# A change to a kernel

A Trainium2 kernel in raw Bass. Each change is traced through the code before it is run; then its result is given, and at the end why.

## The inputs

From the reference program:

~~~python
kernel_name = 'mk_vit_tower_cls_d1_tok_img1024_r4_2d10aa'
~~~

The reference program's inputs, by name, type and shape:

~~~text
x: float32 [8, 256, 64, 2]
cls_tok: float32 [1, 1, 256]
L0_tok_log_dt: float32 [256]
L0_tok_inv_A_real: float32 [256, 64]
L0_tok_A_imag: float32 [256, 64]
L0_tok_B_ri: float32 [256, 64, 2]
L0_attn_W_kqv: float32 [768, 256]
L0_attn_W_proj: float32 [256, 256]
L0_attn_q_norm_w: float32 [16]
L0_attn_k_norm_w: float32 [16]
L0_ffn_ln1_g: float32 [256]
L0_ffn_ln1_b: float32 [256]
L0_ffn_ln2_g: float32 [256]
L0_ffn_ln2_b: float32 [256]
L0_ffn_wq: float32 [256, 256]
L0_ffn_bq: float32 [256]
L0_ffn_wk: float32 [256, 256]
L0_ffn_bk: float32 [256]
L0_ffn_wv: float32 [256, 256]
L0_ffn_bv: float32 [256]
L0_ffn_wo: float32 [256, 256]
L0_ffn_bo: float32 [256]
L0_ffn_gate_w: float32 [256, 8]
L0_ffn_gate_b: float32 [8]
L0_ffn_w1: float32 [8, 256, 1024]
L0_ffn_b1: float32 [8, 1024]
L0_ffn_w2: float32 [8, 1024, 256]
L0_ffn_b2: float32 [8, 256]
~~~

## The kernel

This version passes the check below. Parts that the changes do not touch are left out, as marked.

~~~python
from contextlib import ExitStack
import numpy as np
import concourse.bass as bass
from concourse import mybir
F32 = mybir.dt.float32
BF16 = mybir.dt.bfloat16
I32 = mybir.dt.int32
U32 = mybir.dt.uint32
ALU = mybir.AluOpType
ACT = mybir.ActivationFunctionType
AX = mybir.AxisListType.X
P = 128
B = 8
SEQ = 256
T = SEQ + 1
C = 256
HEADS = 16
D = C // HEADS
NS = 64
KC = C // P
TILES = 2 + B * SEQ // P
PARTS = 6
KS = PARTS * D
GROUPS = HEADS // 4
E = 8
F = 1024
FC = F // P
SLOT_TILES = 24
SLOTS = SLOT_TILES * P
ROW = 2 * C + 1
NEG = -1.0e30
NO_ROW = 1 << 20
AB, AA = 64, 4
CH = 4
HC = 32
def constants():
# ... lines 37 to 55 left out
    cols["prefer"] = np.tile(E - np.arange(E), (P, TILES))
    cols["full"] = np.tile(P * np.arange(TILES - 1), (P, E))
    cols["tile_no"] = np.tile(np.repeat(np.arange(SLOT_TILES), E), (P, 1))
# ... lines 59 to 86 left out
def after(eng, semaphore, value):
    if not (isinstance(value, int) and value <= 0):
        eng.wait_ge(semaphore, value)
def col(x, n=1):
    return slice(x, x + n) if isinstance(x, int) else bass.ds(x, n)
def over(ap, axis, n):
    v = ap.unsqueeze(axis)
    shape = list(v.shape)
    shape[axis] = n
    return v.broadcast_to(shape)
class Layer:
    def __init__(self, name, causal):
        self.name, self.causal = name, causal
        self.s_front, self.s_out = (1, 5) if causal else (7, 1)
        self.s_norm = 1 if causal else 4
        self.s_square, self.s_high = (6, 11) if causal else (20, 10)
def bass_vit_tower(nc, A, out, at, atb, n_table, n_tableb):
    ctx = ExitStack()
    with ctx:
        def sb(name, shape, dt=F32, where=None):
            return (where or ctx).enter_context(nc.sbuf_tensor(name, shape, dt))
        def sem(name):
            return ctx.enter_context(nc.semaphore(name))
        psT = ctx.enter_context(nc.psum_tensor("psT", [P, 4, 512], F32))
        bank4 = ctx.enter_context(nc.psum_tensor("bank4", [P, 512], F32))
        bank5 = ctx.enter_context(nc.psum_tensor("bank5", [P, 512], F32))
        bank6 = ctx.enter_context(nc.psum_tensor("bank6", [P, 512], F32))
        bank7 = ctx.enter_context(nc.psum_tensor("bank7", [P, 512], F32))
        x_seq = nc.dram_tensor("x_seq", [B, SEQ, C], F32, kind="Internal").ap()
        v_cls = [nc.dram_tensor(f"v_cls{n}", [B, C], F32, kind="Internal").ap() for n in range(2)]
        x_sorted = nc.dram_tensor("x_sorted", [SLOTS, ROW], F32, kind="Internal").ap()
# ... lines 118 to 122 left out
        def tab(name, parts=P):
            o, n = at[name]
            return table[0:parts, o:o + n]
# ... lines 126 to 144 left out
        tableb = sb("tableb", [P, n_tableb], BF16, att)
        def tabb(name, parts=P):
            o, n = atb[name]
            return tableb[0:parts, o:o + n]
        identb = tabb("identb")
# ... lines 150 to 152 left out
        QT = [sb(f"QT{n}", [KS, HEADS, T], BF16, att) for n in range(2)]
        KT = [sb(f"KT{n}", [KS, HEADS, T], BF16, att) for n in range(2)]
        QTc = sb("QTc", [KS, HEADS, B], BF16, att)
        KTc = sb("KTc", [KS, HEADS, B], BF16, att)
        QZ = sb("QZ", [KS, HEADS, 31], BF16, att)
        KZ = sb("KZ", [KS, HEADS, 31], BF16, att)
        VA = [sb(f"VA{n}", [P, 2, HEADS, 32], F32, att) for n in range(2)]
        VC = sb("VC", [HEADS, B, D], F32, att)
        VB = sb("VB", [P, HEADS, 32], F32, att)
# ... lines 162 to 178 left out
        NM = sb("NM", [P, 2, HEADS], F32, att)
        NR = sb("NR", [P, 2, HEADS], F32, att)
        MS = sb("MS", [P, 2, 3, 32], BF16, att)
        NMC = sb("NMC", [HEADS, 1], F32, att)
        NRC = sb("NRC", [HEADS, 1], F32, att)
        MC = sb("MC", [HEADS, 1], BF16, att)
        M3 = [sb(f"M3{n}", [KS, T], BF16, att) for n in range(2)]
        EC = sb("EC", [P, T], F32, att)
        NPT = 8
        PT = [sb(f"PT{n}", [P, 2, T], F32, att) for n in range(NPT)]
        OT = sb("OT", [P, GROUPS, T], F32, att)
        OTc = sb("OTc", [P, GROUPS, B], F32, att)
        RZ = sb("RZ", [P, HEADS], F32, att)
        ON = sb("ON", [P, 2, C], F32, att)
        ONT = sb("ONT", [P, 4, P], F32, att)
# ... lines 194 to 240 left out
        for name, causal in (("a", True), ("b", False)):
            L = Layer(name, causal)
# ... lines 243 to 248 left out
            L.qt = sem(name + "_qt"); L.cls = sem(name + "_cls"); L.col0 = sem(name + "_col0")
            L.sq_ps = sem(name + "_sq_ps")
            L.mx = sem(name + "_mx"); L.ms = sem(name + "_ms"); L.scq_ps = sem(name + "_scq_ps")
            L.mc = sem(name + "_mc"); L.m3_ps = sem(name + "_m3_ps"); L.m3 = sem(name + "_m3")
            L.sck_ps = sem(name + "_sck_ps"); L.ec = sem(name + "_ec"); L.vb = sem(name + "_vb")
            L.st_ps = sem(name + "_st_ps"); L.exp = sem(name + "_exp"); L.pv = sem(name + "_pv")
            L.ot_raw = sem(name + "_ot_raw"); L.to_ps = sem(name + "_to_ps"); L.on = sem(name + "_on")
            L.onT_ps = sem(name + "_onT_ps"); L.onT = sem(name + "_onT"); L.otc = sem(name + "_otc")
# ... lines 257 to 274 left out
        passed = sem("passed")
        def settle(eng):
            eng.sem_inc(passed, 1)
        block = ctx.enter_context(nc.Block())
        @block.sync
        def _(sp):
# ... lines 281 to 286 left out
            sp.wait_ge(pad_stored, 16 * SLOT_TILES)
            sp.dma_start(rows_i[:, :, 2 * C:ROW], A["out_row"].unsqueeze(2), allow_slow_non_contiguous=True).then_inc(in_cls, 16)
            sp.dma_start(rows[0:B, 0, C:2 * C], A["cls"]).then_inc(in_cls, 16)
            for e in range(E):
# ... lines 291 to 314 left out
            L = layers[1]
# ... lines 316 to 322 left out
                sp.dma_start(w1b[:, e, :], A["w1"][e, P:C, :]).then_inc(in_w1, 16)
            for e in range(E):
                sp.dma_start(w2[:, e, :, :], A["w2"][e].rearrange("(k p) f -> p k f", p=P)).then_inc(in_w2, 16)
            sp.wait_ge(sorted_out, 16 * (TILES - 1))
            for n in range(2):
                sp.dma_start(xst[n][:, :], x_sorted[n * P:(n + 1) * P, :]).then_inc(m_x[n], 16)
            with sp.Fori(1, SLOT_TILES // 2) as m:
                for n in range(2):
                    sp.wait_ge(m_out[n], 16 * m)
                    sp.dma_start(xst[n][:, :], x_sorted[bass.ds((2 * m + n) * P, P), :]).then_inc(m_x[n], 16)
        def bank(n):
            return {4: bank4, 5: bank5, 6: bank6, 7: bank7}[n]
        def tile_x(c, j):
            return rows[:, col(2 * c + j), C:2 * C].rearrange("p o f -> p (o f)")
        def tile_n(c, j):
            return rows[:, col(2 * c + j), 0:C].rearrange("p o f -> p (o f)")
        def q_from(L, i):
            return 1 + i * P if L.causal else 0
        def pe_turn_tokens(pe, L, c):
            pe.wait_ge(L.hn if L.causal else L.hb, 2 * c + 2)
            for j in range(2):
                for k in range(KC):
                    mm = pe.transpose(bank7[:, (2 * j + k) * P:(2 * j + k + 1) * P], hn[:, j, k * P:(k + 1) * P], ident)
            mm.then_inc(L.hnT_ps, 1)
        def pe_keys_queries(pe, L, c, j):
            if j == 0:
                pe.wait_ge(L.hnT, c + 1)
            else:
                pe.wait_ge(L.qk, 2 * c + 1)
            for k in range(KC):
                mm = pe.matmul(bank7[:, :], hnT[:, 2 * j + k, :], wqkv[:, k, 0:2 * C], start=(k == 0), stop=(k == KC - 1))
            mm.then_inc(L.kq_ps, 1)
        def pe_v(pe, L, c):
            for j in range(2):
                for k in range(KC):
                    mm = pe.matmul(bank7[:, j * C:(j + 1) * C], hnT[:, 2 * j + k, :], wqkv[:, k, 2 * C:3 * C],
                                   start=(k == 0), stop=(k == KC - 1), skip_group_check=True)
            mm.then_inc(L.v_ps, 1)
        def pe_stacks(pe, L, c, steps=range(4)):
            for s in steps:
                j, h0 = s // 2, 8 * (s % 2)
                for q, (st, ps, out_sem, used) in enumerate(((KSt, bank5, L.kt_ps, L.kt), (QSt, bank6, L.qt_ps, L.qt))):
                    if s == 0:
                        pe.wait_ge(L.rest, 8 * c + 6 + 2 * q)
                        after(pe, used, 4 * c)
                    else:
                        pe.wait_ge(used, 4 * c + s)
                    pv = ps[:, :].bitcast(BF16)
                    for n in range(8):
                        mm = pe.transpose(pv[0:KS, n * P:(n + 1) * P],
                                          st[:, j, h0 + n, :, :].rearrange("p a d -> p (a d)"), identb)
                    mm.then_inc(out_sem, 1)
        def pe_scores(pe, L, c, buf, h):
            if h == 0:
                pe.wait_ge(L.kt, 4 * c + 4)
                pe.wait_ge(L.qt, 4 * c + 4)
                pe.wait_ge(L.col0, 3 * c)
            for j in range(2):
                if h:
                    pe.wait_ge(L.mx, 32 * (c - 1) + 2 * (h - 1) + j + 1)
                n = 1 + (j + 1) * P if L.causal else T
                ps = bank(5 + j)
                mm = pe.matmul(ps[:, 0:n], QT[buf][:, h, 1 + j * P:1 + (j + 1) * P], KT[buf][:, h, 0:n],
                               start=True, stop=not L.causal, skip_group_check=True)
                if L.causal:
                    mm = pe.matmul(ps[:, 1 + j * P:1 + (j + 1) * P], identb, tabb("mask_q"),
                                   start=False, stop=True, skip_group_check=True)
                mm.then_inc(L.sq_ps, 1)
        def pe_class_queries(pe, L, c, buf):
            pe.wait_ge(L.mx, 32 * c)
            n = 1 if L.causal else T
            for h in range(HEADS):
                mm = pe.matmul(bank5[0:HEADS, 0:n], QZ[:, h, HEADS - 1 - h:2 * HEADS - 1 - h], KT[buf][:, h, 0:n],
                               start=(h == 0), stop=(h == HEADS - 1))
            mm.then_inc(L.scq_ps, 1)
        def pe_turn_maxima(pe, L, c):
            pe.wait_ge(L.ms, 4 * c)
            pv = bank6[:, :].bitcast(BF16)
            for j in range(2):
                mm = pe.transpose(pv[0:KS, j * P:(j + 1) * P], MS[:, j, :, :].rearrange("p a h -> p (a h)"), identb)
            mm.then_inc(L.m3_ps, 1)
        def pe_class_keys(pe, L, c, buf):
            pe.wait_ge(L.m3, c)
            pe.wait_ge(L.mc, 6 * c)
            pe.wait_ge(L.vb, 2 * c)
            for h in range(HEADS):
                pe.matmul(bank7[0:HEADS, 0:T], KZ[:, h, HEADS - 1 - h:2 * HEADS - 1 - h], QT[buf][:, h, :],
                          start=(h == 0), stop=False)
            pe.matmul(bank7[0:HEADS, 0:T], tabb("selc", KS), M3[buf][:, :], start=False, stop=True).then_inc(L.sck_ps, 1)
        def pe_scores_t(pe, L, c, buf, h):
            n = HEADS * (c - 1) + h
            after(pe, L.exp, n - 1)
            for i in range(2):
                ps = psT[:, 2 * (h % 2) + i, :]
                q0 = q_from(L, i)
                pe.matmul(ps[:, q0:T], KT[buf][:, h, 1 + i * P:1 + (i + 1) * P], QT[buf][:, h, q0:T],
                          start=True, stop=False, skip_group_check=True)
                if L.causal:
                    pe.matmul(ps[:, 1 + i * P:1 + (i + 1) * P], identb, tabb("mask_k"),
                              start=False, stop=False, skip_group_check=True)
                mm = pe.matmul(ps[:, q0:T], tabb("sel", KS)[:, h * P:(h + 1) * P], M3[buf][:, q0:T],
                               start=False, stop=True, skip_group_check=True)
            mm.then_inc(L.st_ps, 1)
        def pe_values(pe, L, c, buf, g):
            if g == 0:
                pe.wait_ge(L.ec, c)
                pe.wait_ge(L.va, c + 1)
            after(pe, L.ot_raw, GROUPS * (c - 1) + g)
            pe.matmul(bank4[:, 0:T], VB[:, 4 * g:4 * g + 4, :].rearrange("p h d -> p (h d)"), EC[:, :],
                      start=True, stop=False, skip_group_check=True)
            pe.wait_ge(L.exp, HEADS * (c - 1) + 4 * g + 4)
            for i in range(2):
                q0 = q_from(L, i)
                for k in range(4):
                    h = 4 * g + k
                    mm = pe.matmul(bank4[32 * k:32 * k + 32, q0:T], VA[buf][:, i, h, :], PT[h % NPT][:, i, q0:T],
                                   start=False, stop=(i == 1), skip_group_check=True)
            mm.then_inc(L.pv, 1)
        def pe_turn_out(pe, L, c, j):
            if j == 0:
                pe.wait_ge(L.ot_raw, GROUPS * c)
            else:
                pe.wait_ge(L.on, 4 * (c - 1) + 2)
            for g in range(GROUPS):
                mm = pe.transpose(bank7[:, g * P:(g + 1) * P], OT[:, g, 1 + j * P:1 + (j + 1) * P], ident)
            mm.then_inc(L.to_ps, 1)
        def pe_turn_on(pe, L, c):
            pe.wait_ge(L.on, 4 * c)
            for j in range(2):
                for k in range(KC):
                    mm = pe.transpose(bank7[:, (2 * j + k) * P:(2 * j + k + 1) * P], ON[:, j, k * P:(k + 1) * P], ident)
            mm.then_inc(L.onT_ps, 1)
        def pe_project(pe, L, c):
            pe.wait_ge(L.onT, c)
            for j in range(2):
                for k in range(KC):
                    mm = pe.matmul(bank7[:, j * C:(j + 1) * C], ONT[:, 2 * j + k, :], wout[:, k, :],
                                   start=(k == 0), stop=(k == KC - 1), skip_group_check=True)
            mm.then_inc(L.pj_ps, 1)
        def pe_front(pe, L, c):
            after(pe, L.v, c)
            pe_turn_tokens(pe, L, c)
            pe_keys_queries(pe, L, c, 0)
            pe_keys_queries(pe, L, c, 1)
            pe.wait_ge(L.qk, 2 * c + 2)
            pe_v(pe, L, c)
            if c == 0:
                pe_stacks(pe, L, c)
        def pe_round(pe, L, k, buf, value=True, score=True, front=True, back=True):
            if value:
                pe.wait_ge(L.v, min(k + 2, B + 1) if isinstance(k, int) else k + 2)
# ... lines 474 to 519 left out
        def score_heads(h):
            return range(max(h - 4, 0) * 8 // 5 if h < 14 else HEADS, min(max(h - 3, 0) * 8 // 5, HEADS))
        def rounds(eng, L, one):
            one(eng, L, 0, 0, value=False, back=False)
            one(eng, L, 1, 1, back=False)
            with eng.Fori(0, 2) as m:
                one(eng, L, 2 * m + 2, 0)
                one(eng, L, 2 * m + 3, 1)
            one(eng, L, 6, 0)
            one(eng, L, 7, 1, front=False)
            one(eng, L, 8, 0, front=False, score=False)
            one(eng, L, 9, 1, front=False, score=False, value=False)
# ... lines 532 to 551 left out
        def pe_routing(pe):
# ... lines 553 to 568 left out
            flat = oh[:, :, :].rearrange("p t e -> p (t e)")
            pe.matmul(bank5[:, 0:TILES * E], tab("before"), flat, start=True, stop=True)
            pe.matmul(bank6[:, 0:TILES * E], tab("ones"), flat, start=True, stop=True).then_inc(r_cnt_ps, 1)
        def pe_experts(pe):
            pe.wait_ge(r_ex, 1)
# ... lines 574 to 576 left out
            with pe.Fori(0, SLOT_TILES // 2) as m:
                for n in range(2):
# ... lines 579 to 585 left out
                    for f in range(2):
                        for k in range(KC):
                            mm = pe.matmul(psT[:, f, :], xT[n][:, k, :],
                                           (w1a, w1b)[k][:, bass.ds(e, 1), f * 512:(f + 1) * 512].rearrange("p o f -> p (o f)"),
                                           start=(k == 0), stop=(k == KC - 1))
                        mm.then_inc(m_mid_ps, 1)
                    pe.wait_ge(m_mid, 2 * s + 2)
                    for k in range(FC):
                        mm = pe.transpose(psT[:, 2 + k // 4, (k % 4) * P:(k % 4 + 1) * P], mid[:, k * P:(k + 1) * P], ident)
                        if k % 4 == 3:
                            mm.then_inc(m_midT_ps, 1)
                    for k in range(FC):
                        pe.wait_ge(m_midT, FC * s + k + 1)
                        mm = pe.matmul(bank4[:, 0:C], midT[:, k, :],
                                       w2[:, bass.ds(e, 1), k, :].rearrange("p o f -> p (o f)"),
                                       start=(k == 0), stop=(k == FC - 1))
                    mm.then_inc(m_y_ps, 1)
                    pe.wait_ge(m_yb, s + 1)
        def heads_of(y, kq):
            return y[:, :, kq * C:(kq + 1) * C].rearrange("p j (h d) -> p j h d", d=D)
        def act_tokens(act, L, c):
            act.wait_ge(L.hnT_ps, c + 1)
            act.activation(hnT[:, :, :].rearrange("p k q -> p (k q)"), bank7[:, :], ACT.Copy).then_inc(L.hnT, 1)
        def act_keys_queries(act, L, c, j):
            if L.causal:
                act.wait_ge(L.kq_ps, 2 * c + j + 1)
                if j == 0:
                    after(act, L.turn, 14 * c)
                act.activation(qk[:, j, :], bank7[:, :], ACT.Copy).then_inc(L.qk, 1)
        def act_v(act, L, c):
            if L.causal:
                act.wait_ge(L.v_ps, c + 1)
                after(act, L.va, c)
                if isinstance(c, int) and c == 1:
                    act.wait_ge(L.v_out, 16)
                act.activation(vt[:, :, :].rearrange("p j f -> p (j f)"), bank7[:, :], ACT.Copy).then_inc(L.v, 1)
        def act_square(act, L, c):
            if L.causal:
                act.wait_ge(L.turn, 14 * c + 3)
                act.activation(yb[:, :, :], ya[:, :, :], ACT.Square).then_inc(L.root, 1)
        def act_root(act, L, c):
            if L.causal:
                act.wait_ge(L.turn, 14 * c + 5)
                act.activation(root0[:, :], msq[:, :], ACT.Ln).then_inc(L.root, 1)
                act.wait_ge(L.root, 3 * c + 2)
                act.activation(root0[:, :], root0[:, :], ACT.Exp, scale=-0.5).then_inc(L.root, 1)
        def act_high(act, L, c, kq):
            if kq == 0:
                act.wait_ge(L.turn if L.causal else L.qk, 14 * c + 14 if L.causal else 2 * c + 2)
                after(act, L.kt_ps, 4 * c)
                after(act, L.qt_ps, 4 * c)
            st = (KSt, QSt)[kq]
            act.activation(st[:, :, :, 0, :], heads_of(ya if L.causal else qk, kq), ACT.Copy).then_inc(L.parts, 1)
        def act_mid(act, L, c, kq):
            st = (KSt, QSt)[kq]
            act.wait_ge(L.rest, 8 * c + kq + 1)
            act.activation(st[:, :, :, 3 if kq == 0 else 1, :], heads_of(yb, kq), ACT.Copy).then_inc(L.parts, 1)
        def act_stacks(act, L, c, buf, steps=range(4)):
            for s in steps:
                j, h0 = s // 2, 8 * (s % 2)
                act.wait_ge(L.kt_ps, 4 * c + s + 1)
                if s == 0:
                    after(act, L.st_ps, HEADS * (c - 2))
                    if isinstance(c, int) and c == 2:
                        act.wait_ge(L.cls, 2)
                act.activation(KT[buf][:, h0:h0 + 8, 1 + j * P:1 + (j + 1) * P],
                               bank5[:, :].bitcast(BF16)[0:KS, :].rearrange("p (h q) -> p h q", q=P),
                               ACT.Copy).then_inc(L.kt, 1)
        def act_maxima(act, L, c, buf):
            act.wait_ge(L.m3_ps, c)
            after(act, L.st_ps, HEADS * (c - 2))
            act.activation(M3[buf][:, 1:T], bank6[:, :].bitcast(BF16)[0:KS, 0:SEQ], ACT.Copy).then_inc(L.m3, 1)
        def act_exp(act, L, c, h):
            n = HEADS * (c - 1) + h
            act.wait_ge(L.st_ps, n + 1)
            after(act, L.pv, GROUPS * (c - 1) + h // 4 - NPT // 4 + 1)
            if L.causal:
                for i in range(2):
                    q0 = q_from(L, i)
                    e = act.activation(PT[h % NPT][:, i, q0:T], psT[:, 2 * (h % 2) + i, q0:T], ACT.Exp)
            else:
                e = act.activation(PT[h % NPT][:, :, :], psT[:, 2 * (h % 2):2 * (h % 2) + 2, 0:T], ACT.Exp)
            e.then_inc(L.exp, 1)
        def act_out(act, L, c, g):
            act.wait_ge(L.pv, GROUPS * (c - 1) + g + 1)
            after(act, L.to_ps, 2 * (c - 1))
            after(act, L.otc, c - 1)
            act.activation(OT[:, g, :], bank4[:, 0:T], ACT.Copy).then_inc(L.ot_raw, 1)
        def act_onT(act, L, c):
            act.wait_ge(L.onT_ps, c)
            act.activation(ONT[:, :, :].rearrange("p k q -> p (k q)"), bank7[:, :], ACT.Copy).then_inc(L.onT, 1)
        def act_front(act, L, c):
            act_tokens(act, L, c)
            act_keys_queries(act, L, c, 0)
            act_keys_queries(act, L, c, 1)
            act_v(act, L, c)
            act_square(act, L, c)
            act_root(act, L, c)
# ... lines 684 to 687 left out
            if c == 0:
                act_stacks(act, L, c, 0)
        def act_round(act, L, k, buf, value=True, score=True, front=True, back=True):
            if value:
                act.wait_ge(L.sck_ps, k)
                after(act, L.pv, GROUPS * (k - 1))
                act.activation(EC[0:HEADS, :], bank7[0:HEADS, 0:T], ACT.Exp).then_inc(L.ec, 1)
            for h in range(HEADS):
                if value:
# ... lines 697 to 722 left out
        def act_attention(act, L):
            for c in range(2):
                act_front(act, L, c)
            rounds(act, L, act_round)
            act.wait_ge(L.onT_ps, B + 1)
            act.activation(ONT[:, 0:KC, 0:B], bank7[:, 0:KC * B].rearrange("p (k b) -> p k b", b=B), ACT.Copy).then_inc(L.onT, 1)
        def tok_steps():
            yield "g0", 0, 0
            yield "g1", 0, 6
            yield "g2", 0, 7
            for k in range(6):
                yield "h", 1 << k, k
        def tok_operands(q, kind, width, k):
            def pick(ap):
                return ap.rearrange("p (j q g) -> p j q g", j=4, q=4)[:, :, q, :]
            G, H = (gre[q % 2], gim[q % 2]), (hre[q % 2], him[q % 2])
            if kind == "g0":
                x = tuple(cin[:, n, :, :].rearrange("p c (j q g) -> p q c j g", j=4, q=4)[:, q] for n in range(2))
                y = tuple(over(pick(zin[:, 3 + n, :]), 1, B) for n in range(2))
                o = tuple(g[:, :, 0, :].rearrange("p (j g) c -> p c j g", j=4) for g in G)
                return x, y, o, lambda t: t[:, 0:B * HC].rearrange("p (c j g) -> p c j g", c=B, j=4)
            zz = lambda n: pick(zn[:, k, :] if n == 2 else zp[:, n, k, :])
            if kind in ("g1", "g2"):
                w = B if kind == "g1" else 2 * B
                def rows_of(t, lo):
                    return t[:, :, :, :].rearrange("p (j g) a c -> p j g (a c)", j=4)[:, :, :, lo:lo + w]
                x = tuple(rows_of(g, 0) for g in G)
                y = tuple(over(zz(n), 3, w) for n in range(2))
                o = tuple(rows_of(g, w) for g in G)
            else:
                w = width
                def rows_of(t, lo):
                    return t[:, :, :].rearrange("p (j g) b -> p j g b", j=4)[:, :, :, lo:lo + w]
                x = tuple(rows_of(h, 0) for h in H)
                y = tuple(over(zz(n), 3, w) for n in (0, 2))
                o = tuple(rows_of(h, w) for h in H)
            return x, y, o, lambda t: t[:, 0:HC * w].rearrange("p (j g b) -> p j g b", j=4, g=8)
        def dve_norm_stats(dve, c, x, stat, mv, s_stat, s_mv):
            settle(dve)
            for j in range(2):
                dve.bn_stats(stat[:, j, :], x(j)).then_inc(s_stat, 1)
            dve.wait_ge(s_stat, 2 * c + 2)
            settle(dve)
            for j in range(2):
                dve.bn_aggr(mv[:, j, :], stat[:, j, :]).then_inc(s_mv, 1)
        def dve_norm_out(dve, c, x, o, mv, rstd, s_rstd, s_out):
            dve.wait_ge(s_rstd, 2 * c + 2)
            for j in range(2):
                dve.tensor_scalar(o(j), x(j), mv[:, j, 0:1], rstd[:, j, :], ALU.subtract, ALU.mult).then_inc(s_out, 1)
        def dve_stats(dve, L, c):
            if L.causal:
                dve_norm_stats(dve, c, lambda j: tile_x(c, j), stat, mv, L.stat, L.mv)
            else:
                dve_norm_stats(dve, c, lambda j: tile_x(c, j), stat2, mv2, L.stat_a, L.mv_a)
# ... lines 777 to 789 left out
        def dve_keys_queries(dve, L, c, j):
            if not L.causal:
                dve.wait_ge(L.kq_ps, 2 * c + j + 1)
                if j == 0:
                    after(dve, L.parts, 4 * c)
                dve.tensor_tensor(qk[:, j, :], bank7[:, :], vecs[:, 0:2 * C], ALU.add).then_inc(L.qk, 1)
        def dve_v(dve, L, c):
            if not L.causal:
                dve.wait_ge(L.v_ps, c + 1)
                after(dve, L.va, c)
                if isinstance(c, int) and c == 1:
                    dve.wait_ge(L.v_out, 16)
                dve.tensor_tensor(vt[:, :, :], bank7[:, :].rearrange("p (j f) -> p j f", j=2),
                                  over(vecs[:, 2 * C:3 * C], 1, 2), ALU.add).then_inc(L.v, 1)
        def rope_table(name, c, d0, d1):
            first = 0 if isinstance(c, int) and c == 0 else 1
            t = tab(name).rearrange("p (k d) -> p k d", d=D)[:, first:first + 2, d0:d1]
            return over(t, 2, 2 * HEADS)
        def by_head(t):
            return t[:, :, :].rearrange("p j (h d) -> p j h d", d=D)
        def dve_turn(dve, L, c):
            if L.causal:
                dve.wait_ge(L.qk, 2 * c + 2)
                after(dve, L.rest, 8 * c)
                q, o, E2 = by_head(qk), by_head(yb), D // 2
                dve.tensor_tensor(o[:, :, :, 0:E2], q[:, :, :, E2:D], rope_table("sin", c, 0, E2), ALU.mult).then_inc(L.turn, 1)
                dve.tensor_tensor(o[:, :, :, E2:D], q[:, :, :, 0:E2], rope_table("sin", c, E2, D), ALU.mult).then_inc(L.turn, 1)
        def dve_turned(dve, L, c):
            if L.causal:
                dve.wait_ge(L.turn, 14 * c + 2)
                dve.wait_ge(L.rc, c + 1)
                dve.tensor_tensor(ya[:, :, :], ya[:, :, :], yb[:, :, :], ALU.add).then_inc(L.turn, 1)
        def dve_squares(dve, L, c):
            if L.causal:
                dve.wait_ge(L.root, 3 * c + 1)
                dve.tensor_reduce(ss[:, :], yb[:, :, :].rearrange("p j (h d) -> p (j h) d", d=D), AX, ALU.add).then_inc(L.turn, 1)
                dve.wait_ge(L.turn, 14 * c + 4)
                dve.tensor_scalar(msq[:, :], ss[:, :], 1.0 / D, 1e-18, ALU.mult, ALU.max).then_inc(L.turn, 1)
        def dve_scale(dve, L, c):
            if L.causal:
# ... lines 830 to 850 left out
        def dve_rest(dve, L, c, kq):
            y, st = ya if L.causal else qk, (KSt, QSt)[kq]
            dve.wait_ge(L.parts, 4 * c + kq + 1)
            if L.causal:
                dve.wait_ge(L.turn, 14 * c + 14)
            dve.tensor_tensor(heads_of(yb, kq), heads_of(y, kq), st[:, :, :, 0, :], ALU.subtract).then_inc(L.rest, 1)
        def dve_low(dve, L, c):
            k = 8 * c
            for kq, st in ((0, KSt), (1, QSt)):
                dve.wait_ge(L.parts, 4 * c + 2 + kq + 1)
                dve.wait_ge(L.rest, k + kq + 1)
                dve.tensor_tensor(st[:, :, :, 5 if kq == 0 else 2, :], heads_of(yb, kq),
                                  st[:, :, :, 3 if kq == 0 else 1, :], ALU.subtract).then_inc(L.rest, 1)
            dve.tensor_copy(KSt[:, :, :, 1:3, :].rearrange("p j h a d -> p (j h) a d"),
                            over(KSt[:, :, :, 0, :].rearrange("p j h d -> p (j h) d"), 2, 2)).then_inc(L.rest, 1)
            dve.tensor_copy(KSt[:, :, :, 4, :], KSt[:, :, :, 3, :]).then_inc(L.rest, 1)
            dve.tensor_copy(QSt[:, :, :, 3:5, :], QSt[:, :, :, 0:2, :]).then_inc(L.rest, 1)
            dve.tensor_copy(QSt[:, :, :, 5, :], QSt[:, :, :, 0, :]).then_inc(L.rest, 1)
        def dve_stacks(dve, L, c, buf, steps=range(4)):
            for s in steps:
                j, h0 = s // 2, 8 * (s % 2)
                dve.wait_ge(L.qt_ps, 4 * c + s + 1)
                if s == 0:
                    after(dve, L.st_ps, HEADS * (c - 2))
                    if isinstance(c, int) and c == 2:
                        dve.wait_ge(L.cls, 2)
                dve.tensor_copy(QT[buf][:, h0:h0 + 8, 1 + j * P:1 + (j + 1) * P],
                                bank6[:, :].bitcast(BF16)[0:KS, :].rearrange("p (h q) -> p h q", q=P)).then_inc(L.qt, 1)
        def dve_max(dve, L, c, h):
            for j in range(2):
                n = 1 + (j + 1) * P if L.causal else T
                dve.wait_ge(L.sq_ps, 32 * (c - 1) + 2 * h + j + 1)
                dve.tensor_reduce(NM[:, j, h:h + 1], bank(5 + j)[:, 0:n], AX, ALU.max, negate=True).then_inc(L.mx, 1)
        def dve_maxima(dve, L, c):
            dve.wait_ge(L.mx, 32 * c)
            after(dve, L.m3_ps, c - 1)
            ms = [MS[:, :, k, 0:HEADS] for k in range(3)]
            dve.tensor_copy(ms[0], NM[:, :, :]).then_inc(L.ms, 1)
            dve.wait_ge(L.ms, 4 * (c - 1) + 1)
            dve.tensor_tensor(NR[:, :, :], NM[:, :, :], ms[0], ALU.subtract).then_inc(L.ms, 1)
            dve.wait_ge(L.ms, 4 * (c - 1) + 2)
            dve.tensor_copy(ms[1], NR[:, :, :]).then_inc(L.ms, 1)
            dve.wait_ge(L.ms, 4 * (c - 1) + 3)
            dve.tensor_tensor(ms[2], NR[:, :, :], ms[1], ALU.subtract).then_inc(L.ms, 1)
        def dve_class_maxima(dve, L, c, buf):
            n = 1 if L.causal else T
            dve.wait_ge(L.scq_ps, c)
            after(dve, L.st_ps, HEADS * (c - 2))
            k = 6 * (c - 1)
            dve.tensor_reduce(NMC[:, :], bank5[0:HEADS, 0:n], AX, ALU.max, negate=True).then_inc(L.mc, 1)
            dve.wait_ge(L.mc, k + 1)
            dve.tensor_copy(M3[buf][0:HEADS, 0:1], NMC[:, :]).then_inc(L.mc, 1)
            dve.wait_ge(L.mc, k + 2)
            dve.tensor_tensor(NRC[:, :], NMC[:, :], M3[buf][0:HEADS, 0:1], ALU.subtract).then_inc(L.mc, 1)
            dve.wait_ge(L.mc, k + 3)
            dve.tensor_copy(MC[:, :], NRC[:, :]).then_inc(L.mc, 1)
            dve.wait_ge(L.mc, k + 4)
            dve.tensor_copy(M3[buf][32:32 + HEADS, 0:1], MC[:, :]).then_inc(L.mc, 1)
            dve.tensor_tensor(M3[buf][64:64 + HEADS, 0:1], NRC[:, :], MC[:, :], ALU.subtract).then_inc(L.mc, 1)
        def dve_out(dve, L, c, j, parts=P):
            n = 4 * (c - 1) + 2 * j
            dve.wait_ge(L.to_ps, 2 * (c - 1) + j + 1)
            after(dve, L.on, n)
            after(dve, L.onT_ps, c - 1)
            v = bank7[0:parts, :].rearrange("p (h d) -> p h d", d=32)
            dve.reciprocal(RZ[0:parts, :], v[:, :, D]).then_inc(L.on, 1)
            dve.wait_ge(L.on, n + 1)
            dve.tensor_tensor(ON[0:parts, j, :].rearrange("p (h d) -> p h d", d=D), v[:, :, 0:D],
                              over(RZ[0:parts, :], 2, D), ALU.mult).then_inc(L.on, 1)
        def dve_add(dve, L, c):
            o = C if L.causal else 0
            dve.wait_ge(L.pj_ps, c)
            t = rows[:, col(2 * c, 2), o:o + C]
            dve.tensor_tensor(t, t, bank7[:, :].rearrange("p (j f) -> p j f", j=2), ALU.add).then_inc(L.h, 1)
        def dve_front(dve, L, c):
# ... lines 926 to 937 left out
            if c == 0:
                dve_stacks(dve, L, c, 0)
        def dve_round(dve, L, k, buf, value=True, score=True, front=True, back=True):
            if front:
                dve_stats(dve, L, k + 2)
# ... lines 943 to 989 left out
        def dve_routing(dve):
            dve.wait_ge(in_moe, 64)
            with dve.Fori(0, TILES // 2) as c:
                dve.wait_ge(r_res, 2 * c + 1)
                settle(dve)
                for j in range(2):
                    dve.bn_stats(stat3[:, j, :], tile_n(c, j)).then_inc(r_stat, 1)
                dve.wait_ge(r_stat, 2 * c + 2)
                settle(dve)
                for j in range(2):
                    dve.bn_aggr(mv3[:, j, :], stat3[:, j, :]).then_inc(r_mv, 1)
# ... lines 1001 to 1009 left out
            def step(ins):
                ins.then_inc(r_step, 1)
                n_r[0] += 1
                dve.wait_ge(r_step, n_r[0])
            dve.wait_ge(r_lg, TILES // 2)
            step(dve.tensor_reduce(lmax[:, :], lg[:, :, :], AX, ALU.max))
            step(dve.tensor_tensor(lc[:, :, :], lg[:, :, :], over(lmax[:, :], 2, E), ALU.is_equal))
            step(dve.tensor_tensor(lc[:, :, :], lc[:, :, :], tab("prefer").rearrange("p (t e) -> p t e", e=E), ALU.mult))
            step(dve.tensor_reduce(lmax[:, :], lc[:, :, :], AX, ALU.max))
            step(dve.tensor_scalar(lmax[:, :], lmax[:, :], 1.0, None, ALU.max))
            step(dve.tensor_tensor(oh[:, :, :], lc[:, :, :], over(lmax[:, :], 2, E), ALU.is_equal))
            step(dve.tensor_tensor(oh[:, :, :], oh[:, :, :], over(tab("valid"), 2, E), ALU.mult))
# ... lines 1022 to 1026 left out
            step(dve.tensor_tensor(bigv, over(cum[:, :, TILES - 1], 2, TILES - 1),
                                   tab("full").rearrange("p (e k) -> p e k", e=E), ALU.is_gt))
            step(dve.tensor_reduce(nt[:, :], bigv, AX, ALU.add))
            step(dve.tensor_tensor_scan(ct[:, :], tab("ones")[:, 0:E], nt[:, :], 0.0, ALU.mult, ALU.add))
            step(dve.tensor_tensor(base[:, :], ct[:, :], nt[:, :], ALU.subtract))
# ... lines 1032 to 1036 left out
            step(dve.tensor_tensor(lc[:, :, :], lc[:, :, :], oh[:, :, :], ALU.mult))
            step(dve.tensor_reduce(slotf[:, :], lc[:, :, :], AX, ALU.add))
            dve.tensor_copy(slot[:, :], slotf[:, :]).then_inc(r_slot, 1)
            step(dve.tensor_tensor(exf[:, :, :], over(ct[:, :], 1, SLOT_TILES),
                                   tab("tile_no").rearrange("p (s e) -> p s e", e=E), ALU.is_le))
            step(dve.tensor_reduce(exr[:, :], exf[:, :, :], AX, ALU.add))
            dve.tensor_scalar(ex[:, :], exr[:, :], float(E - 1), None, ALU.min).then_inc(r_ex, 1)
            dve.wait_ge(r_ex, 1)
        def dve_experts(dve):
            with dve.Fori(0, SLOT_TILES // 2) as m:
                for n in range(2):
                    s = 2 * m + n
                    e = dve.value_load(ex[0:1, bass.ds(s, 1)], min_val=0, max_val=E - 1)
                    for k in range(FC):
                        if k % 4 == 0:
                            dve.wait_ge(m_midT_ps, 2 * s + k // 4 + 1)
                        dve.tensor_scalar(midT[:, k, :], psT[:, 2 + k // 4, (k % 4) * P:(k % 4 + 1) * P],
                                          b1t[:, bass.ds(e, 1), k], 0.0, ALU.add, ALU.max).then_inc(m_midT, 1)
                    dve.wait_ge(m_y_ps, s + 1)
                    dve.tensor_tensor(yo[n][:, :], bank4[:, 0:C], b2r[:, bass.ds(e, 1), :].rearrange("p o f -> p (o f)"),
                                      ALU.add).then_inc(m_yb, 1)
                    dve.wait_ge(m_yb, s + 1)
                    dve.tensor_tensor(yo[n][:, :], yo[n][:, :], xst[n][:, C:2 * C], ALU.add).then_inc(m_yo, 1)
        def root(pool, c, ve, mv, half, rstd, s_mv, s_rstd, eps):
            pool.wait_ge(s_mv, 2 * c + 2)
            settle(pool)
            pool.tensor_scalar(ve[:, :, :], mv[:, :, 1:2], eps, None, ALU.add).then_inc(s_rstd, 1)
            pool.wait_ge(s_rstd, 2 * c + 1)
            pool.tensor_tensor(rstd[:, :, :], ve[:, :, :], half.unsqueeze(2), ALU.pow).then_inc(s_rstd, 1)
        def pool_norm(pool, L, c):
            if not L.causal:
                root(pool, c, ve2, mv2, half[:, :], rstd2, L.mv_a, L.rstd_a, 1e-5)
            root(pool, c, ve, mv, half[:, :], rstd, L.mv, L.rstd, 1e-5)
        def pool_turn(pool, L, c):
            if L.causal:
                pool.wait_ge(L.qk, 2 * c + 2)
                after(pool, L.rest, 8 * c)
                after(pool, L.parts, 4 * c)
                pool.tensor_tensor(by_head(ya), by_head(qk), rope_table("cos", c, 0, D), ALU.mult).then_inc(L.rc, 1)
        def pool_values(pool, L, c, buf):
            pool.wait_ge(L.v, c + 1)
            after(pool, L.pv, GROUPS * (c - 2))
            settle(pool)
            pool.tensor_copy(VA[buf][:, :, :, 0:D], by_head(vt)).then_inc(L.va, 1)
        def pool_column(pool, L, c, buf):
            after(pool, L.st_ps, HEADS * (c - 2))
            after(pool, L.scq_ps, c - 1)
            settle(pool)
            pool.tensor_copy(KT[buf][:, :, 0:1], KTc[:, :, col(c - 1)]).then_inc(L.col0, 1)
            pool.tensor_copy(QT[buf][:, :, 0:1], QTc[:, :, col(c - 1)]).then_inc(L.col0, 1)
            pool.tensor_copy(QZ[:, :, HEADS - 1:HEADS], QTc[:, :, col(c - 1)]).then_inc(L.col0, 1)
        def pool_class(pool, L, c):
            after(pool, L.sck_ps, c - 1)
            after(pool, L.pv, GROUPS * (c - 1))
            settle(pool)
            pool.tensor_copy(KZ[:, :, HEADS - 1:HEADS], KTc[:, :, col(c - 1)]).then_inc(L.vb, 1)
            pool.tensor_tensor(VB[0:HEADS, :, 0:D], over(VC[:, col(c - 1), :].rearrange("p o d -> p (o d)"), 1, HEADS),
                               tab("own", HEADS).rearrange("p (h d) -> p h d", d=D), ALU.mult).then_inc(L.vb, 1)
        def pool_round(pool, L, k, buf, value=True, score=True, front=True, back=True):
            if value:
                pool_class(pool, L, k)
            if back:
                pool.wait_ge(L.ot_raw, GROUPS * (k - 1))
                settle(pool)
                pool.tensor_copy(OTc[:, :, col(k - 2)], OT[:, :, 0:1]).then_inc(L.otc, 1)
            if score:
                pool_column(pool, L, k + 1, 1 - buf)
            if front:
                pool_norm(pool, L, k + 2)
                pool_turn(pool, L, k + 2)
                pool_values(pool, L, k + 2, buf)
        def pool_attention(pool, L):
            pool.wait_ge(L.in_vec, 16)
            pool.wait_ge(cleared, 13 if L.causal else 15)
            if L.causal:
                pool.memset(half[:, :], -0.5).then_inc(h_one, 1)
                pool.wait_ge(h_one, 5)
            for c in range(2):
                pool_norm(pool, L, c)
                pool_turn(pool, L, c)
                pool_values(pool, L, c, c)
                if c == 0:
                    pool.wait_ge(L.kt, 4)
                    pool.wait_ge(L.qt, 4)
                    pool.tensor_copy(KTc[:, :, :], KT[0][:, :, 1:1 + B]).then_inc(L.cls, 1)
                    pool.tensor_copy(QTc[:, :, :], QT[0][:, :, 1:1 + B]).then_inc(L.cls, 1)
                    pool.wait_ge(L.cls, 2)
            pool.wait_ge(L.vc, 16)
            rounds(pool, L, pool_round)
        def pool_routing(pool):
# ... lines 1127 to 1130 left out
            with pool.Fori(0, TILES // 2) as c:
# ... lines 1132 to 1134 left out
                pool.wait_ge(r_res, 2 * c + 1)
                settle(pool)
                pool.tensor_tensor(x2, x2, n2, ALU.add).then_inc(r_res, 1)
                root(pool, c, ve3, mv3, half3[:, :], rstd3, r_mv, r_rstd, 1e-5)
                pool.wait_ge(r_hn, 2 * c + 2)
                settle(pool)
                pool.tensor_tensor(n2, n2, over(lnv[:, 0:C], 1, 2), ALU.mult).then_inc(r_hb, 1)
                pool.wait_ge(r_hb, 2 * c + 1)
                settle(pool)
                pool.tensor_tensor(gn[:, :, :], n2, over(lnv[:, C:2 * C], 1, 2), ALU.add).then_inc(r_hb, 1)
                pool.wait_ge(r_gT, 2 * c + 2)
        def pool_scatter(pool):
# ... lines 1147 to 1156 left out
            with pool.Fori(0, SLOT_TILES // 2) as m:
                for n in range(2):
                    pool.wait_ge(m_yo, 2 * m + n + 1)
                    settle(pool)
                    pool.indirect_dma_start(
                        out=out.rearrange("b t f -> (b t) f"),
# ... lines 1163 to 1168 left out
        def _(pe):
            pe.wait_ge(in_tab, 16)
            for q in range(CH):
                pe.wait_ge(z_done, q + 1)
                pe.wait_ge(zi_done, q + 1)
                for n in range(2):
                    ps = bank5 if n == 0 else bank6
                    if q:
                        pe.wait_ge(x_sb, 2 * (q - 1) + n + 1)
                    v = ps[:, :].rearrange("p (g b) -> p g b", b=AB)
                    lo, hi = n * 64, n * 64 + 64
                    for g in range(8):
                        for part, (gg, hh) in enumerate(((gre, hre), (gim, him))):
                            for j in range(4):
                                r = 8 * j + g
                                mm = pe.matmul(v[32 * j:32 * j + 32, g, :],
                                               gg[q % 2][lo:hi, r, :, :].rearrange("p a c -> p (a c)"),
                                               hh[q % 2][lo:hi, r, :], start=(part == 0), stop=(part == 1),
                                               skip_group_check=True)
                    mm.then_inc(x_ps, 1)
            for L in layers:
# ... lines 1190 to 1193 left out
        def _(act):
            act.wait_ge(in_z, 32)
            act.activation(zt[:, 0:2, :], zin[:, 0:2, :], ACT.Exp).then_inc(exp_in, 1)
            for q in range(CH):
                for n in range(2):
# ... lines 1199 to 1208 left out
            with act.Fori(0, SLOT_TILES // 2) as m:
                for n in range(2):
# ... lines 1211 to 1213 left out
                    for f in range(2):
                        act.wait_ge(m_mid_ps, 2 * s + f + 1)
                        act.activation(mid[:, f * 512:(f + 1) * 512], psT[:, f, :], ACT.Copy).then_inc(m_mid, 1)
        @block.vector
        def _(dve):
            dve.memset(rows[:, 0:2, 0:2 * C], 0.0).then_inc(filled, 1)
            n_z = [0]
            def z(ins):
                ins.then_inc(z_step, 1)
                n_z[0] += 1
                dve.wait_ge(z_step, n_z[0])
# ... lines 1225 to 1280 left out
            for n in range(2):
                dve.memset(M3[n][:, :], 0.0).then_inc(cleared, 1)
                dve.memset(VA[n][:, :, :, :], 0.0).then_inc(cleared, 1)
            dve.memset(VB[:, :, :], 0.0).then_inc(cleared, 1)
            dve.memset(QZ[:, :, :], 0.0).then_inc(cleared, 1)
            dve.memset(KZ[:, :, :], 0.0).then_inc(cleared, 1)
            dve.wait_ge(cleared, 9)
            for n in range(2):
                dve.memset(VA[n][:, :, :, D:D + 1], 1.0).then_inc(cleared, 1)
            dve.tensor_copy(VB[0:HEADS, :, D:D + 1], tab("ident")[0:HEADS, 0:HEADS].unsqueeze(2)).then_inc(cleared, 1)
            dve.wait_ge(cleared, 12)
# ... lines 1292 to 1324 left out
def kernel(**inputs):
# ... lines 1326 to 1329 left out
    def by_state(x):
        return x.reshape(2, P, NS).transpose(0, 2, 1).reshape(P, P)
    def rep(x):
        return np.broadcast_to(x.reshape(1, -1), (P, x.size))
# ... lines 1334 to 1337 left out
    ker = dict(
# ... lines 1339 to 1344 left out
        vecs=np.stack([
            np.concatenate([rep(np.tile(a["L0_attn_k_norm_w"], HEADS)), rep(np.tile(a["L0_attn_q_norm_w"], HEADS)),
# ... lines 1347 to 1355 left out
    for k, v in ker.items():
        arrays["in_" + k] = np.ascontiguousarray(v)
        args[k] = nc.dram_tensor("in_" + k, v.shape, mybir.dt.from_np(v.dtype), kind="ExternalInput").ap()
    out = nc.dram_tensor("out", (B, T, C), F32, kind="ExternalOutput").ap()
# ... lines 1360 to 1363 left out
~~~

## The check

Each version is built for the chip and then run in the instruction-level simulator with its race detector on. The run must end, and the outputs must be finite and agree with the reference within bounds. A version can fail by a data race, a semaphore race, a deadlock, NaN or inf, wrong values, a read of memory that it has not written, or a refusal by the build. The simulator fills memory that was never written with NaN and refuses most reads of bytes that still belong to an earlier tile.

## Change 1, to the kernel above

~~~diff
--- before.py
+++ after.py
@@ -338,6 +338,18 @@
             return rows[:, col(2 * c + j), 0:C].rearrange("p o f -> p (o f)")
         def q_from(L, i):
             return 1 + i * P if L.causal else 0
+        def score_ps(L, h, j):
+            if L.causal:
+                return bank(5 + h % 2)[:, j * (1 + P):j * (1 + P) + 1 + (j + 1) * P]
+            return bank(5 + j)[:, 0:T]
+        def score_t_ps(L, h, i):
+            if L.causal:
+                return psT[:, h % 4, i * SEQ:i * SEQ + SEQ - i * P]
+            return psT[:, 2 * (h % 2) + i, 0:T]
+        def weights(L, h, i):
+            if L.causal:
+                return PT[h % NPT][:, :, :].rearrange("p i q -> p (i q)")[:, i * SEQ:i * SEQ + SEQ - i * P]
+            return PT[h % NPT][:, i, 0:T]
         def pe_turn_tokens(pe, L, c):
             pe.wait_ge(L.hn if L.causal else L.hb, 2 * c + 2)
             for j in range(2):
@@ -378,10 +390,10 @@
                 pe.wait_ge(L.qt, 4 * c + 4)
                 pe.wait_ge(L.col0, 3 * c)
             for j in range(2):
-                if h:
-                    pe.wait_ge(L.mx, 32 * (c - 1) + 2 * (h - 1) + j + 1)
+                if h >= (2 if L.causal else 1):
+                    pe.wait_ge(L.mx, 32 * (c - 1) + 2 * (h - 2) + 2 if L.causal else 32 * (c - 1) + 2 * (h - 1) + j + 1)
                 n = 1 + (j + 1) * P if L.causal else T
-                ps = bank(5 + j)
+                ps = score_ps(L, h, j)
                 mm = pe.matmul(ps[:, 0:n], QT[buf][:, h, 1 + j * P:1 + (j + 1) * P], KT[buf][:, h, 0:n],
                                start=True, stop=not L.causal, skip_group_check=True)
                 if L.causal:
@@ -404,29 +416,30 @@
         def pe_class_keys(pe, L, c, buf):
             pe.wait_ge(L.m3, c)
             pe.wait_ge(L.mc, 6 * c)
-            pe.wait_ge(L.vb, 2 * c)
+            pe.wait_ge(L.vb, 2 * c - 1)
             for h in range(HEADS):
                 pe.matmul(bank7[0:HEADS, 0:T], KZ[:, h, HEADS - 1 - h:2 * HEADS - 1 - h], QT[buf][:, h, :],
                           start=(h == 0), stop=False)
             pe.matmul(bank7[0:HEADS, 0:T], tabb("selc", KS), M3[buf][:, :], start=False, stop=True).then_inc(L.sck_ps, 1)
         def pe_scores_t(pe, L, c, buf, h):
             n = HEADS * (c - 1) + h
-            after(pe, L.exp, n - 1)
+            after(pe, L.exp, n - 3 if L.causal else n - 1)
             for i in range(2):
-                ps = psT[:, 2 * (h % 2) + i, :]
+                ps = score_t_ps(L, h, i)
                 q0 = q_from(L, i)
-                pe.matmul(ps[:, q0:T], KT[buf][:, h, 1 + i * P:1 + (i + 1) * P], QT[buf][:, h, q0:T],
+                pe.matmul(ps, KT[buf][:, h, 1 + i * P:1 + (i + 1) * P], QT[buf][:, h, q0:T],
                           start=True, stop=False, skip_group_check=True)
                 if L.causal:
-                    pe.matmul(ps[:, 1 + i * P:1 + (i + 1) * P], identb, tabb("mask_k"),
+                    pe.matmul(ps[:, 0:P], identb, tabb("mask_k"),
                               start=False, stop=False, skip_group_check=True)
-                mm = pe.matmul(ps[:, q0:T], tabb("sel", KS)[:, h * P:(h + 1) * P], M3[buf][:, q0:T],
+                mm = pe.matmul(ps, tabb("sel", KS)[:, h * P:(h + 1) * P], M3[buf][:, q0:T],
                                start=False, stop=True, skip_group_check=True)
             mm.then_inc(L.st_ps, 1)
         def pe_values(pe, L, c, buf, g):
             if g == 0:
                 pe.wait_ge(L.ec, c)
                 pe.wait_ge(L.va, c + 1)
+                pe.wait_ge(L.vb, 2 * c)
             after(pe, L.ot_raw, GROUPS * (c - 1) + g)
             pe.matmul(bank4[:, 0:T], VB[:, 4 * g:4 * g + 4, :].rearrange("p h d -> p (h d)"), EC[:, :],
                       start=True, stop=False, skip_group_check=True)
@@ -435,7 +448,7 @@
                 q0 = q_from(L, i)
                 for k in range(4):
                     h = 4 * g + k
-                    mm = pe.matmul(bank4[32 * k:32 * k + 32, q0:T], VA[buf][:, i, h, :], PT[h % NPT][:, i, q0:T],
+                    mm = pe.matmul(bank4[32 * k:32 * k + 32, q0:T], VA[buf][:, i, h, :], weights(L, h, i),
                                    start=False, stop=(i == 1), skip_group_check=True)
             mm.then_inc(L.pv, 1)
         def pe_turn_out(pe, L, c, j):
@@ -660,9 +673,8 @@
             act.wait_ge(L.st_ps, n + 1)
             after(act, L.pv, GROUPS * (c - 1) + h // 4 - NPT // 4 + 1)
             if L.causal:
-                for i in range(2):
-                    q0 = q_from(L, i)
-                    e = act.activation(PT[h % NPT][:, i, q0:T], psT[:, 2 * (h % 2) + i, q0:T], ACT.Exp)
+                n_t = SEQ + P
+                e = act.activation(PT[h % NPT][:, :, :].rearrange("p i q -> p (i q)")[:, 0:n_t], psT[:, h % 4, 0:n_t], ACT.Exp)
             else:
                 e = act.activation(PT[h % NPT][:, :, :], psT[:, 2 * (h % 2):2 * (h % 2) + 2, 0:T], ACT.Exp)
             e.then_inc(L.exp, 1)
@@ -878,9 +890,8 @@
                                 bank6[:, :].bitcast(BF16)[0:KS, :].rearrange("p (h q) -> p h q", q=P)).then_inc(L.qt, 1)
         def dve_max(dve, L, c, h):
             for j in range(2):
-                n = 1 + (j + 1) * P if L.causal else T
                 dve.wait_ge(L.sq_ps, 32 * (c - 1) + 2 * h + j + 1)
-                dve.tensor_reduce(NM[:, j, h:h + 1], bank(5 + j)[:, 0:n], AX, ALU.max, negate=True).then_inc(L.mx, 1)
+                dve.tensor_reduce(NM[:, j, h:h + 1], score_ps(L, h, j), AX, ALU.max, negate=True).then_inc(L.mx, 1)
         def dve_maxima(dve, L, c):
             dve.wait_ge(L.mx, 32 * c)
             after(dve, L.m3_ps, c - 1)
@@ -1085,22 +1096,25 @@
             pool.tensor_copy(KT[buf][:, :, 0:1], KTc[:, :, col(c - 1)]).then_inc(L.col0, 1)
             pool.tensor_copy(QT[buf][:, :, 0:1], QTc[:, :, col(c - 1)]).then_inc(L.col0, 1)
             pool.tensor_copy(QZ[:, :, HEADS - 1:HEADS], QTc[:, :, col(c - 1)]).then_inc(L.col0, 1)
-        def pool_class(pool, L, c):
+        def pool_class_key(pool, L, c):
             after(pool, L.sck_ps, c - 1)
+            settle(pool)
+            pool.tensor_copy(KZ[:, :, HEADS - 1:HEADS], KTc[:, :, col(c - 1)]).then_inc(L.vb, 1)
+        def pool_class_value(pool, L, c):
             after(pool, L.pv, GROUPS * (c - 1))
             settle(pool)
-            pool.tensor_copy(KZ[:, :, HEADS - 1:HEADS], KTc[:, :, col(c - 1)]).then_inc(L.vb, 1)
             pool.tensor_tensor(VB[0:HEADS, :, 0:D], over(VC[:, col(c - 1), :].rearrange("p o d -> p (o d)"), 1, HEADS),
                                tab("own", HEADS).rearrange("p (h d) -> p h d", d=D), ALU.mult).then_inc(L.vb, 1)
         def pool_round(pool, L, k, buf, value=True, score=True, front=True, back=True):
             if value:
-                pool_class(pool, L, k)
+                pool_class_value(pool, L, k)
             if back:
                 pool.wait_ge(L.ot_raw, GROUPS * (k - 1))
                 settle(pool)
                 pool.tensor_copy(OTc[:, :, col(k - 2)], OT[:, :, 0:1]).then_inc(L.otc, 1)
             if score:
                 pool_column(pool, L, k + 1, 1 - buf)
+                pool_class_key(pool, L, k + 1)
             if front:
                 pool_norm(pool, L, k + 2)
                 pool_turn(pool, L, k + 2)
~~~

### Trace

1. The diff, hunk by hunk.
 - New helpers: `score_ps` (causal: bank 5 + h%2, both j in one bank), `score_t_ps` (causal: one psT bank h%4 for both i), `weights` (causal: packed PT columns).
 - `pe_scores`: waits on L.mx from h = 2 (causal) and writes through `score_ps`.
 - `pe_class_keys`: L.vb threshold 2c becomes 2c-1.
 - `pe_scores_t`: L.exp threshold n-1 becomes n-3 (causal), packed target, mask at columns 0:P.
 - `pe_values`: new wait L.vb 2c, and moving operand `weights`.
 - `act_exp`: one causal ACTIVATE of 384 columns.
 - `dve_max`: reads `score_ps`.
 - `pool_class` is split: KZ moves to round k for c = k+1, VB stays in round k.

2. Shapes of the score tiles. In layer a, j = 0 takes columns 0:129 and j = 1 takes 129:386, inside 512 fp32. `n` is 129 and 257, equal to the slices. The mask lands at relative 1:129 and 129:257, inside each slice. `dve_max` reduces exactly the same slices. Extents agree.

3. Accumulation bits in that bank. The j = 1 matmul has `start=True`, which clears bits of the whole bank, including columns 0:129. Does j = 0 still need its bits? Its mask matmul with `stop=True` was issued earlier, and the Trainium skill's PSUM page says matmuls complete in program order. The j = 0 sum is finished and data are kept, so no value is lost.

4. Reuse of the bank two heads later. Head h waits for L.mx at 32(c-1) + 2(h-2) + 2. For c = 1, h = 2 that is 2: both reductions of head 0, the last reader of bank 5. For h = 15 it is 28, both reductions of head 13 in bank 6. For h = 1 there is no mx wait; bank 6 was last evacuated by `dve_stacks`, and the h = 0 wait `pe.wait_ge(L.qt, 4 * c + 4)` covers that. Between heads the reuse is ordered.

5. Inside one head: can VectorE read the bank while TensorE writes it? `mm.then_inc(L.sq_ps, 1)` sits inside `for j in range(2)`, so it fires after j = 0 alone. For c = 1, h = 0: sq_ps becomes 1 when the j = 0 mask matmul completes. `dve.wait_ge(L.sq_ps, 32 * (c - 1) + 2 * h + j + 1)` then waits for 1, and the reduce reads bank 5, columns 0:129, all 128 partitions.
 Meanwhile TensorE goes on to j = 1 of h = 0, with no wait at all, and writes bank 5, columns 129:386, all partitions. For h = 2, j = 1 waits for mx 2, the same value j = 0 already met. Neither waits for head h's own first reduction, which brings mx to 2h + 1.
 Before the change the two tiles were in bank 5 and bank 6. Now a TensorE write and a VectorE read share bank and quadrants. The Trainium skill's PSUM page states that such a pair collides even at disjoint columns, and that guarding must be by bank and quadrant. No printed line orders them. This repeats for every causal head. The 257-column matmul and the reduce follow from the same instant, so overlap is the ordinary schedule rather than a rare one.

6. Transposed scores. In psT bank h%4, i = 0 takes 0:256 (queries 1..256) and i = 1 takes 256:384 (queries 129..256). `QT[buf][:, h, q0:T]` has 256 and 128 columns. The diagonal mask starts at q0 in both cases, so 0:P is right. st_ps is raised once, after both i, so ScalarE does not read between them. L.exp at n-3 means exponentials 0..n-4 are done; bank h%4 was last read by n-4. For n = 4 the wait is 1. Ordered by bank.

7. PT packing. PT rows flatten to 514 columns; 384 are written and `weights` reads 0:256 and 256:384. Outputs `bank4[..., q0:T]` are 256 and 128 wide. All read bytes are written by the one ACTIVATE before L.exp rises. The untouched L.pv wait guards PT reuse.

8. L.vb counts. Round 0: key(1) gives 1. Round 1: value(1) gives 2, key(2) gives 3. Round k: value(k) gives 2k, key(k+1) gives 2k+1. Round 8 has no score, so value(8) ends at 16. `pe_class_keys` at c needs 2c-1, which is key(c); `pe_values` at c needs 2c, which is value(c). Both increments come from Pool in a fixed sequence. Could value(c) land ahead of key(c)? The skill describes GpSimd as strict FIFO per core, and completion joins all eight, so each core's share of key(c) precedes its share of value(c). The thresholds match.

9. KZ and VB hazards, and deadlock. key(k+1) waits `after(pool, L.sck_ps, c - 1)`, that is sck_ps k, the previous KZ reader. value(k) waits for pv 4(k-1), the previous VB reader. PE's class keys at k need only vb 2k-1 from Pool round k-1, so the new sck_ps wait in Pool round k has no cycle in the printed lines. Where `pe_round` places the calls is left out. The pv ordering dropped from the KZ path is restated for EC by `after(act, L.pv, GROUPS * (k - 1))`.

10. Layer b takes the non-causal branches: `bank(5 + j)`, the mx wait per j from h = 1, psT slices 0:T. These equal the earlier code.

11. Weighing. Operands, sums and the L.vb split hold. The fault is the unordered VectorE read of a bank in which TensorE writes the second half of the same head, first met at head 0 of the first score round of layer a. Values would not differ by logic, so the forecast is a report by the race detector: a PSUM bank conflict. The remaining doubt is whether disjoint columns of one bank are reported.

Verdict before the run: it fails with a data race (chance of passing: 20 in 100).

### Result

The version failed with a data race.

~~~text
PsumBankConflict: PSUM bank conflict (core 0): DVE READ(bank5) and the earlier PE WRITE(bank5) both use PSUM bank 5, partitions 0-31, and nothing orders them: the earlier instruction is PE instruction #676 and engine DVE is only synchronized with PE instructions through #674.
Prior Instruction I-927 :  PE Matmult out=[dt.float32@bank5_set+258:[[512, 128], [1, 128]]] in=[dt.bfloat16@tableb_set+128:[[2448, 128], [1, 128]], dt.bfloat16@tableb_set:[[2448, 128], [1, 128]]] start_tensor_calc=False stop_tensor_calc=True tile_size=(128, 128) tile_position=(0, 0)  update:S[a_sq_ps]++1
Current Instruction I-8426 : DVE TensorReduce wait:S[a_sq_ps]>=1 out=[dt.float32@NM_set:[[32, 128], [1, 1]]] in=[dt.float32@bank5_set:[[512, 128], [1, 129]]] op=AluOpType.max axis=AxisListType.X negate=True  update:S[a_mx]++1
~~~

## Trying a fix

Step 5 found it. `PE` #676 (I-927), at column 258, is the j = 1 mask matmul of head 0; #674, raising `a_sq_ps` to 1, is the j = 0 mask. I-8426 waits for only 1. The reduce must wait for both halves, count 2.

~~~diff
--- before.py
+++ after.py
@@ -891,5 +891,5 @@
         def dve_max(dve, L, c, h):
             for j in range(2):
-                dve.wait_ge(L.sq_ps, 32 * (c - 1) + 2 * h + j + 1)
+                dve.wait_ge(L.sq_ps, 32 * (c - 1) + 2 * h + (2 if L.causal else j + 1))
                 dve.tensor_reduce(NM[:, j, h:h + 1], score_ps(L, h, j), AX, ALU.max, negate=True).then_inc(L.mx, 1)
         def dve_maxima(dve, L, c):
~~~

Both causal reductions of a head now follow both of its mask matmuls, and head h + 2 still waits for both reductions before reusing the bank. TensorE needs no reduction of the same head to finish j = 1, so the later wait closes no cycle. Layer b keeps its counts. The remaining risk is a hidden second fault, chiefly the split `L.vb` counts or the earlier class keys in bank 7 against left-out code. Chance of passing: 84 in 100.

The patched version passed the check.

The pass bears out the forecast; the `L.vb` split passed only as part of the whole and is not proven alone, and the patched version was not run on a chip. It cures the fault and gives up the overlap of the first reduction with the j = 1 matmuls. "The reduce must wait for both halves" is too strong: a TensorE wait for `L.mx` at `32 * (c - 1) + 2 * h + 1` before j = 1 would also order the pair.

## Why change 1 failed

The deciding rule is the Trainium skill's, on its PSUM page: two engines must not use one bank and quadrant at once, even at disjoint columns. Before the change `bank(5 + j)` gave each half its own bank, and the per-j mx wait guarded its reuse by the next head. A chip would likewise raise `PSUM_COLLISION`, with wrong reads, when the accesses overlap (not run).

The trace in hindsight. The forecast was right, and by the right cause. Step 5 decided it, and the message settles step 11's doubt: disjoint columns of one bank are reported. The patched version keeps the packed PT columns, the n-3 wait and the L.vb split, so the pass supports steps 6 to 8 in the simulator. Step 9's freedom from a cycle rests partly on the left-out `pe_round`, as it says; the pass supports it. Step 4 accounts for bank 6 in the first round only; in later rounds the order depends on left-out code too.

To carry over. When two PSUM tiles that had a bank each are packed into one bank, check that a wait orders every read against every matmul that shares its bank and quadrant: either the reader's semaphore threshold covers the matmul, or the matmul waits for the reader. Disjoint columns do not keep two different engines apart.
